# Vision block: depthwise convolutions, row and column attention, GELU MLP

A Trainium2 kernel in raw Bass, and a series of changes to it. Each change is traced through the code, then its result is given.

The kernel runs five phases in order: a position convolution, row attention, column attention, a second convolution and an MLP. In `conv_phase` sixteen images, in four batches of four, alternate between two `X` buffers; the tensor engine convolves each channel into rotating `cv_ps` banks and scalar copies the result back into `X`. Vector then centres and scales each image (first convolution) or adds the attention output (second), scalar and gpsimd write bf16 high and low halves into `hl`, and the tensor engine transposes them into rotating `tr_ps` banks. Scalar and vector copy the transposes into `xrt` and `xct`, and sync stores those and loads later batches. Each engine follows its own program, and within a phase counted semaphores are all that order one engine against another.

## The inputs

The reference program's inputs, by name, type and shape:

~~~text
x: float32 [16, 56, 56, 64]
L0_conv_mask_h: float32 [8, 56, 56]
L0_conv_mask_w: float32 [8, 56, 56]
L0_conv_pos_w: float32 [3, 3, 1, 64]
L0_conv_pos_b: float32 [64]
L0_conv_ln1_g: float32 [64]
L0_conv_ln1_b: float32 [64]
L0_conv_q_w: float32 [64, 64]
L0_conv_q_b: float32 [64]
L0_conv_k_w: float32 [64, 64]
L0_conv_k_b: float32 [64]
L0_conv_v_w: float32 [64, 64]
L0_conv_v_b: float32 [64]
L0_conv_lepe_w: float32 [5, 5, 1, 64]
L0_conv_lepe_b: float32 [64]
L0_conv_out_w: float32 [64, 64]
L0_conv_out_b: float32 [64]
L0_conv_ln2_g: float32 [64]
L0_conv_ln2_b: float32 [64]
L0_conv_fc1_w: float32 [64, 256]
L0_conv_fc1_b: float32 [256]
L0_conv_fc2_w: float32 [256, 64]
L0_conv_fc2_b: float32 [64]
~~~

## The kernel

This version passes the check below. Parts that the changes do not touch are left out, as marked.

~~~python
from contextlib import ExitStack
import concourse.bass as bass
from concourse import mybir
F32 = mybir.dt.float32
BF16 = mybir.dt.bfloat16
ALU = mybir.AluOpType
ACT = mybir.ActivationFunctionType
AX = mybir.AxisListType
B, H, W, C = 16, 56, 56, 64
NH, KD, FF = 8, 8, 256
EPS = 1e-6
SCALE = KD ** -0.5
L = 56
LINES = 14
PAIRS = LINES // 2
G = H // LINES
NCH = B * G
CW = LINES * L
HALF = CW // 2
S8 = NH * L
R1 = 64
VW = 4 * 36
TAIL = 60
class Alloc:
    def __init__(self, nc, ctx, tag):
        self.nc, self.ctx, self.tag, self.sems = nc, ctx, tag, []
        ctx.callback(self.close)
    def close(self):
        self.nc.all_engine_barrier()
        self.nc.clear_and_free_semaphores(self.sems)
        self.nc.all_engine_barrier()
    def sb(self, name, shape, dt):
        return self.ctx.enter_context(self.nc.sbuf_tensor(f"{self.tag}_{name}", shape, dt))
    def ps(self, name, shape, dt):
        return self.ctx.enter_context(self.nc.psum_tensor(f"{self.tag}_{name}", shape, dt))
    def sem(self, name):
        self.sems.append(self.nc.alloc_semaphore(f"{self.tag}_{name}"))
        return self.sems[-1]
# ... lines 39 to 43 left out
def attention_phase(nc, tag, rows, xt_d, mask_d, w_d, b_d, ln_g, ln_b, v_d, out_d):
    with ExitStack() as ctx:
# ... lines 46 to 107 left out
        def lines(t):
            return (t if isinstance(t, bass.AP) else t[:, :]).rearrange("p (l q) -> p l q", q=L)
        def chunk_tokens(dram, i, v):
            if rows:
                return dram.rearrange("b (g l) q c -> (b g) q l c", l=LINES)[4 * i + v]
            return dram.rearrange("b q (g l) c -> b g q l c", l=LINES)[i, v]
# ... lines 114 to 123 left out
        def cnt(i, v, per, plus):
            return i * (4 * per) + (v * per + plus)
        def nxt(i, v, d):
            return (i + 1, v + d - 4) if v + d >= 4 else (i, v + d)
# ... lines 128 to 157 left out
        K_SP, K_POOL = range(0, 5), range(5, 8)
        Q_SP, Q_POOL = (range(0, 5), range(0, 5)), (range(5, 8), range(5, 8))
        NK_SP, NK_POOL = len(K_SP), len(K_POOL)
        NQ_SP, NQ_POOL = sum(map(len, Q_SP)), sum(map(len, Q_POOL))
        @block.sync
        def _(sp):
# ... lines 164 to 220 left out
            def body(i, v, more_s, more_p):
                if more_s:
                    fill_q(sp, *nxt(i, v, 1), *Q_SP, qx_in)
                if more_p:
                    if not rows:
                        load_v(*nxt(i, v, 2))
                    fill_k(sp, *nxt(i, v, 2), K_SP, kx_in)
                    if not (isinstance(i, int) and i == B - 1 and v >= 1):
                        load_x(*nxt(i, v, 3))
                    if rows:
# ... lines 231 to 238 left out
        def _(pool):
            def build_vx(i, v):
                u = v % 2
                if rows:
                    wait(pool, v_sb, cnt(i, v, 1, 1))
                else:
                    wait(pool, v_io[u], i * 64 + (v // 2) * 32 + 32)
                wait(pool, pv_done, cnt(i, v, 7, -21))
                dst = vx[v][:, 0:PAIRS * VW].rearrange("p (j a i r d) -> p j a i r d", a=4, i=2, r=2, d=9)
                src = vf[u][:, :].rearrange("p (j i a d) -> p j a i d", i=2, a=4, d=8)
                for r in range(2):
                    rows_ = slice(64 * r, 64 * r + L)
                    for h in range(2):
                        pool.tensor_copy(dst[rows_, :, :, h, r, 0:8], src[rows_, :, :, h, :]).then_inc(vx_done, 1)
            def first():
                identity_on(pool, ident, zeroed, unit)
                pool.wait_ge(ready, 1)
                build_vx(0, 0)
                fill_k(pool, 0, 0, K_POOL, kx_in_sw)
                fill_q(pool, 0, 0, *Q_POOL, qx_in_sw)
                build_vx(0, 1)
                fill_k(pool, 0, 1, K_POOL, kx_in_sw)
            def body(i, v, more_s, more_p):
                if more_s:
                    fill_q(pool, *nxt(i, v, 1), *Q_POOL, qx_in_sw)
                if more_p:
                    fill_k(pool, *nxt(i, v, 2), K_POOL, kx_in_sw)
                    build_vx(*nxt(i, v, 2))
            loop(pool, body, first)
        @block.tensor
        def _(pe):
# ... lines 270 to 284 left out
            def project_q(i, v):
                project(i, v, 0, q_proj, lambda h: [(k_lo, cnt(i, v, 2, h + 1))])
            def project_v(i, v):
                wait(pe, q_lo, cnt(i, v, 2, 1))
                x = lines(xt[v % 2])
                for j in range(PAIRS):
                    for part, w in enumerate((w1[2], w2[2])):
                        for r in range(2):
                            ins = pe.matmul(pj[0][64 * r:64 * r + L, C * j:C * j + C], x[:, PAIRS * r + j, :],
# ... lines 294 to 310 left out
            def maxima(i, v):
                pe.wait_ge(max_done, cnt(i, v, 7, 7))
                pe.transpose(s_ps[1][0:120, 0:128], mm[v % 2][:, 0:120], ident[:, :]).then_inc(mt_done, 1)
# ... lines 314 to 365 left out
            def body(i, v, more_s, more_p):
                n1, n2 = nxt(i, v, 1), nxt(i, v, 2)
                for j in range(PAIRS):
                    scores_t(i, v, j)
                    if j:
                        products(i, v, j - 1)
                    elif not (isinstance(i, int) and i == 0 and v == 0):
                        products(*nxt(i, v, -1) if v else (i - 1, 3), PAIRS - 1)
                    if more_p and j == 0:
                        project_k(*n2)
                    if more_s:
# ... lines 377 to 380 left out
                        else:
                            maxima(*n1)
                    if more_p and j == 1:
                        project_q(*n2)
                    if rows and more_p and j == 3:
                        project_v(*n2)
            loop(pe, body, first)
            products(B - 1, 3, PAIRS - 1)
        @block.scalar
        def _(act):
            def high_k(i, v):
                wait(act, s_done, cnt(i, v, 7, -21))
                wait(act, st_done, cnt(i, v, 7, -21))
                for h in range(2):
                    cols = slice(HALF * h, HALF * h + HALF)
                    act.wait_ge(k_proj, cnt(i, v, 2, h + 1))
                    act.activation(k_hilo[v][:, cols], pj[h][:, 0:HALF], ACT.Identity,
                                   bias=bias[:, 1:2]).then_inc(k_hi, 1)
            def high_q(i, v):
                u = v % 2
                if isinstance(i, int) and i == 0 and v < 2:
                    pass
                elif v < 2:
                    filled(act, qx_in, qx_in_sw, i - 1, v + 2, NQ_SP, NQ_POOL)
                else:
                    filled(act, qx_in, qx_in_sw, i, v - 2, NQ_SP, NQ_POOL)
                for h in range(2):
                    cols = slice(HALF * h, HALF * h + HALF)
                    act.wait_ge(q_proj, cnt(i, v, 2, h + 1))
                    act.activation(q_src[u][:, 1, cols], pj[h][:, 0:HALF], ACT.Identity,
                                   bias=bias[:, 0:1]).then_inc(q_hi, 1)
            def exps(i, v, j):
                t = 7 * v + j
                act.wait_ge(st_done, i * 28 + t + 1)
                wait(act, pv_done, i * 28 + t - 3)
                act.activation(prob[t % 4][:, :, 0:L], st_ps[t % 2][:, 0:S8].rearrange("p (s q) -> p s q", q=L),
                               ACT.Exp).then_inc(exp_done, 1)
            def first():
                act.wait_ge(ready, 1)
                for v in range(2):
                    high_k(0, v)
                    high_q(0, v)
            def body(i, v, more_s, more_p):
                n2 = nxt(i, v, 2)
                for j in range(PAIRS):
                    exps(i, v, j)
                    if more_p and j == 0:
                        high_k(*n2)
                    if more_p and j == 1:
                        high_q(*n2)
            loop(act, body, first)
        @block.vector
        def _(dve):
# ... lines 434 to 519 left out
                def done(ins):
                    step[0] += 1
                    ins.then_inc(prep, 1)
                def settled():
                    dve.wait_ge(prep, step[0])
# ... lines 525 to 586 left out
            def body(i, v, more_s, more_p):
                n1, n2 = nxt(i, v, 1), nxt(i, v, 2)
                for j in range(PAIRS):
                    if j == 0 and not (isinstance(i, int) and i == 0 and v == 0):
                        normalise(*(nxt(i, v, -1) if v else (i - 1, 3)), 2)
                    if more_s and j == 0:
                        line_max(*n1, 0)
                    if more_p and j == 0:
                        low_k(*n2)
                    if more_s:
                        if j < PAIRS - 1:
                            line_max(*n1, j + 1)
                        else:
                            spread_max(*n1)
                    if more_p and j == 1:
                        low_q(*n2)
                    if j == 3:
                        normalise(i, v, 0)
                        if rows and more_p:
                            values(*n2)
                    if j == 6:
                        normalise(i, v, 1)
            loop(dve, body, first)
            normalise(B - 1, 3, 2)
NB4 = 4
NBATCH = B // NB4
J = H // 2
P2 = 2 * W
def conv_phase(nc, tag, pos, src_d, taps_d, bias_d, add_d, x1_d, xr_d, xc_d):
    R = 1 if pos else 2
    D = 2 * R + 1
    with ExitStack() as ctx:
        al = Alloc(nc, ctx, tag)
        sb, sem = al.sb, al.sem
        T = sb("taps", [128, 3, P2, C], F32)
        X = [sb(f"x{u}", [128, NB4, J + 2, C], F32) for u in range(2)]
        hl = [sb(f"hl{u}", [P2, J, 2 * C], BF16) for u in range(2)]
        xrt = [sb(f"xrt{u}", [128, G, CW], BF16) for u in range(2)]
        if pos:
            xc = [sb(f"xc{u}", [P2, J, C], F32) for u in range(2)]
            sq = sb("sq", [P2, J, C], F32)
            xct = sb("xct", [128, W, H], BF16)
            st = [sb(f"st{u}", [P2, 4, J], F32) for u in range(2)]
            half = sb("half", [P2, J], F32)
        else:
            add = [sb(f"add{u}", [P2, J, C], F32) for u in range(3)]
# ... lines 633 to 644 left out
        zeroed, unit = sem("zeroed"), sem("unit")
        taps_zero, taps_in, bias_in = sem("taps_zero"), sem("taps_in"), sem("bias_in")
        select_zero, selected = sem("select_zero"), sem("selected")
        ones_set, framed = sem("ones_set"), sem("framed")
        split = sem("split")
        pick_zero, pick_done = sem("pick_zero"), sem("pick_done")
        band_done = sem("band_done")
        band_act, band_dve = sem("band_act"), sem("band_dve")
        x_in = [sem(f"x_in{u}") for u in range(2)]
        add_in = [sem(f"add_in{u}") for u in range(3)]
        added = sem("added")
        id_done = sem("id_done")
        conv_done = sem("conv_done")
        conv_out = sem("conv_out")
        tr_done = sem("tr_done")
        xr_sb, xc_sb = sem("xr_sb"), sem("xc_sb")
        mean_in, mean_sb, xc_done = sem("mean_in"), sem("mean_sb"), sem("xc_done")
        sq_done, var_in, var_sb, rs_done = sem("sq_done"), sem("var_in"), sem("var_sb"), sem("rs_done")
        xn_done, hi_done, lo_done = sem("xn_done"), sem("hi_done"), sem("lo_done")
        half_done = sem("half_done")
        x1_out = [sem(f"x1_out{q}") for q in range(NB4)]
        xr_out = [sem(f"xr_out{u}") for u in range(2)]
        xc_out = sem("xc_out")
        def tokens(dram, b):
            return dram[b].rearrange("(j r) w c -> (r w) j c", r=2)
        images = [(b, q) for b in range(NBATCH) for q in range(NB4)]
        SPLIT_STEPS = 9
        EDGES = (0, 1, W - 2, W - 1)
        block = ctx.enter_context(nc.Block())
        @block.sync
        def _(sp):
            def load(b, q):
                u = b % 2
                if b >= 2:
                    n = NB4 * (b - 2) + q
                    if pos:
                        sp.wait_ge(xc_done, n + 1)
                        sp.wait_ge(x1_out[q], 16 * (b - 1))
                    else:
                        sp.wait_ge(lo_done, n + 1)
                        sp.wait_ge(hi_done, n + 1)
                sp.dma_start(X[u][0:P2, q, 1:J + 1, :], tokens(src_d, NB4 * b + q)).then_inc(x_in[u], 16)
            def load_add(n):
                if n >= 3:
                    sp.wait_ge(added, n - 2)
                sp.dma_start(add[n % 3][:, :, :], tokens(add_d, n)).then_inc(add_in[n % 3], 16)
            LAG = 3
            def store_t(n):
                sp.wait_ge(xr_sb, G * (n + 1))
                sp.dma_start(xr_d[G * n:G * n + G].rearrange("g p t -> p g t"), xrt[n % 2][:, :, :]).then_inc(
                    xr_out[n % 2], 16)
                if pos:
                    sp.wait_ge(xc_sb, G * (n + 1))
                    sp.dma_start(xc_d[G * n:G * n + G].rearrange("g p t -> p g t"),
                                 xct[:, :, :].rearrange("p (g l) h -> p g (l h)", g=G)).then_inc(xc_out, 16)
            sp.wait_ge(taps_zero, 1)
            for k in range(3):
                sp.dma_start(tap_f[32 * k:32 * k + D * D, :], taps_d.rearrange("a b c -> (a b) c")).then_inc(taps_in, 16)
            src = bass.AP(bias_d.tensor, bias_d.offset, [[C, 1], [0, P2], [1, C]])
            sp.dma_start(T[P2:P2 + 1, 1, :, :], src).then_inc(bias_in, 16)
            for b in range(2):
                sp.wait_ge(framed, b + 1)
                for q in range(NB4):
                    load(b, q)
            if not pos:
                for n in range(3):
                    load_add(n)
            for n, (b, q) in enumerate(images):
                if pos:
                    sp.wait_ge(conv_out, 16 * (b + 1))
                    sp.dma_start(tokens(x1_d, n), X[b % 2][0:P2, q, 1:J + 1, :]).then_inc(x1_out[q], 16)
                elif n and n + 2 < B:
                    load_add(n + 2)
                if n >= LAG:
                    store_t(n - LAG)
                if n and images[n - 1][0] + 2 < NBATCH:
                    load(images[n - 1][0] + 2, images[n - 1][1])
            for n in range(B - LAG, B):
                store_t(n)
            for u in range(2):
                sp.wait_ge(xr_out[u], 16 * B // 2)
            if pos:
                sp.wait_ge(xc_out, 16 * B)
                for q in range(NB4):
                    sp.wait_ge(x1_out[q], 16 * NBATCH)
        BANKS = [(d, r2, w) for d in range(3) for r2 in range(2) for w in range(0, W, 8)]
        def bank_out(eng, copy, n, done):
            d, r2, w = BANKS[n]
            eng.wait_ge(band_done, n + 1)
            copy(T[0:P2, d, W * r2 + w:W * r2 + w + 8, :],
                 cv_ps[n % 4][0:P2, :].rearrange("p (w c) -> p w c", c=C)).then_inc(done, 1)
        @block.gpsimd
        def _(pool):
            pool.memset(diag[:, :, :, :].rearrange("p s r z -> p (s r z)"), 0.0)
            pool.memset(middle[:, :], 0.0).then_inc(select_zero, 1)
            pool.wait_ge(select_zero, 1)
            for k in range(3):
                pool.affine_select(out=diag[:, :, :, :], in_=diag[:, :, :, :], compare_op=ALU.not_equal, fill=1.0,
                                   base=-32 * k - D * (R - 3), pattern=[[-D, 6], [-D, 2], [-1, D]],
                                   channel_multiplier=1).then_inc(select_zero, 1)
                pool.affine_select(out=middle[:, :], in_=middle[:, :], compare_op=ALU.not_equal, fill=1.0,
                                   base=-32 * k - R * D - R, pattern=[[0, 1]], channel_multiplier=1).then_inc(select_zero, 1)
                pool.wait_ge(select_zero, 2 * k + 3)
            pool.sem_inc(selected, 1)
            for u in range(2):
                pool.memset(X[u][96:128].rearrange("p n j c -> p (n j c)"), 1.0).then_inc(ones_set, 1)
                pool.wait_ge(ones_set, u + 1)
                pool.memset(X[u][:, :, 0:J + 2:J + 1, :], 0.0).then_inc(framed, 1)
                if u == 0:
                    identity_on(pool, ident, zeroed, unit)
                    pool.wait_ge(unit, 1)
            if pos:
                pool.memset(half[:, :], -0.5).then_inc(half_done, 1)
                pool.wait_ge(half_done, 1)
            for n, (b, q) in enumerate(images):
                u = n % 2
                if pos:
                    def lo(n):
                        u = n % 2
                        pool.wait_ge(hi_done, n + 1)
                        if n >= 2:
                            pool.wait_ge(tr_done, G * (n - 1))
                        pool.tensor_tensor(hl[u][:, :, C:2 * C], xc[u][:, :, :], hl[u][:, :, 0:C],
                                           ALU.subtract).then_inc(lo_done, 1)
                    if n:
                        lo(n - 1)
                    pool.wait_ge(var_sb, n + 1)
                    pool.tensor_tensor(st[u][:, 3, :], st[u][:, 2, :], half[:, :], ALU.pow).then_inc(rs_done, 1)
                    if n == B - 1:
                        lo(n)
                else:
                    pool.wait_ge(hi_done, n + 1)
                    if n >= 2:
                        pool.wait_ge(tr_done, G * (n - 1))
                    pool.tensor_tensor(hl[u][:, :, C:2 * C], X[b % 2][0:P2, q, 1:J + 1, :], hl[u][:, :, 0:C],
                                       ALU.subtract).then_inc(lo_done, 1)
        @block.tensor
        def _(pe):
            def conv(b, cg):
                u, t = b % 2, 16 * b + cg
                if cg == 0:
                    pe.wait_ge(framed, u + 1)
                    pe.wait_ge(x_in[u], 16 * NB4 * (b // 2 + 1))
                if t >= 4:
                    pe.wait_ge(conv_out, t - 3)
                for k in range(4):
                    c = 4 * cg + k
                    for d in (1, 0, 2):
                        kp = P2 + 1 if d == 1 else P2
                        ins = pe.matmul(cv_ps[t % 4][0:P2, P2 * k:P2 * k + P2].rearrange("p (n j) -> p n j", j=J),
                                        T[0:kp, d, :, c], X[u][0:kp, :, d:d + J, c], start=d == 1, stop=d == 2)
                ins.then_inc(conv_done, 1)
            pe.wait_ge(split, SPLIT_STEPS)
            pe.wait_ge(pick_done, 2)
            for n, (d, r2, w) in enumerate(BANKS):
                if n >= 4:
                    pe.wait_ge(band_act if n % 2 == 0 else band_dve, n // 2 - 1)
                for k in range(8):
                    s = 2 * d - r2 + 1
                    rows = edge[:, s, EDGES.index(w + k), :] if w + k in EDGES else \
                        pick[:, s, W - w - k:3 * W - w - k]
                    ins = pe.matmul(cv_ps[n % 4][0:P2, C * k:C * k + C], rows, tap3[:, :], start=True, stop=True)
                ins.then_inc(band_done, 1)
            pe.wait_ge(band_act, len(BANKS) // 2)
            pe.wait_ge(band_dve, len(BANKS) // 2)
            pe.wait_ge(bias_in, 16)
            pe.wait_ge(framed, 1)
            pe.wait_ge(id_done, 1)
            for cg in range(16):
                conv(0, cg)
            def transposes(n):
                pe.wait_ge(lo_done, n + 1)
                for g in range(G):
                    t = G * n + g
                    if t >= 4:
                        pe.wait_ge(xr_sb, t - 3)
                        if pos:
                            pe.wait_ge(xc_sb, t - 3)
                    for j in range(PAIRS):
                        ins = pe.transpose(tr_ps[t % 4][:, P2 * j:P2 * j + P2], hl[n % 2][:, PAIRS * g + j, :],
                                           ident_b[0:P2, 0:P2])
                    ins.then_inc(tr_done, 1)
            for n, (b, q) in enumerate(images):
                if b + 1 < NBATCH:
                    for cg in range(4):
                        conv(b + 1, 4 * q + cg)
                if n:
                    transposes(n - 1)
            transposes(B - 1)
        @block.scalar
        def _(act):
            def conv_copy(b, cg):
                t = 16 * b + cg
                act.wait_ge(conv_done, t + 1)
                act.activation(X[b % 2][0:P2, :, 1:J + 1, 4 * cg:4 * cg + 4].rearrange("p n j c -> p c n j"),
                               cv_ps[t % 4][0:P2, 0:4 * P2].rearrange("p (c n j) -> p c n j", c=4, j=J),
                               ACT.Copy).then_inc(conv_out, 1)
            def high(n):
                b, q = images[n]
                if pos:
                    act.wait_ge(xn_done, n + 1)
                else:
                    act.wait_ge(added, n + 1)
                if n >= 2:
                    act.wait_ge(tr_done, G * (n - 1))
                src = xc[n % 2][:, :, :] if pos else X[b % 2][0:P2, q, 1:J + 1, :]
                act.activation(hl[n % 2][:, :, 0:C], src, ACT.Copy).then_inc(hi_done, 1)
            def row_copy(n):
                if n >= 2:
                    act.wait_ge(xr_out[n % 2], 16 * (n // 2))
                for g in range(G):
                    act.wait_ge(tr_done, G * n + g + 1)
                    act.activation(xrt[n % 2][:, g, :], tr_ps[(G * n + g) % 4][:, 0:CW],
                                   ACT.Copy).then_inc(xr_sb, 1)
            act.wait_ge(unit, 1)
            act.activation(ident_b[:, :], ident[:, :], ACT.Copy).then_inc(id_done, 1)
            for n in range(0, len(BANKS), 2):
                bank_out(act, lambda o, i: act.activation(o, i, ACT.Copy), n, band_act)
            for cg in range(16):
                conv_copy(0, cg)
            for n, (b, q) in enumerate(images):
                if pos:
                    act.wait_ge(xc_done, n + 1)
                    if n:
                        act.wait_ge(var_in, n)
                    act.activation(sq[:, :, :], xc[n % 2][:, :, :], ACT.Square).then_inc(sq_done, 1)
                    if n:
                        high(n - 1)
                else:
                    high(n)
                if n >= 2:
                    row_copy(n - 2)
                if b + 1 < NBATCH:
                    for cg in range(4):
                        conv_copy(b + 1, 4 * q + cg)
            if pos:
                high(B - 1)
            row_copy(B - 2)
            row_copy(B - 1)
        @block.vector
        def _(dve):
            def add_attention(n):
                b, q = images[n]
                x = X[b % 2][0:P2, q, 1:J + 1, :]
                dve.wait_ge(conv_out, 16 * (b + 1))
                dve.wait_ge(add_in[n % 3], 16 * (n // 3 + 1))
                dve.tensor_tensor(x, x, add[n % 3][:, :, :], ALU.add).then_inc(added, 1)
            def center(n):
                b, q = images[n]
                u, x1 = n % 2, X[b % 2][0:P2, q, 1:J + 1, :]
                dve.wait_ge(conv_out, 16 * (b + 1))
                if n >= 2:
                    dve.wait_ge(rs_done, n - 1)
                dve.tensor_reduce(st[u][:, 0, :], x1, AX.X, ALU.add).then_inc(mean_in, 1)
                dve.wait_ge(mean_in, n + 1)
                dve.tensor_scalar(st[u][:, 1, :], st[u][:, 0, :], -1.0 / C, None, ALU.mult).then_inc(mean_sb, 1)
                dve.wait_ge(mean_sb, n + 1)
                if n >= 2:
                    dve.wait_ge(lo_done, n - 1)
                    dve.wait_ge(hi_done, n - 1)
                dve.tensor_tensor(xc[u][:, :, :], x1, st[u][:, 1, :].unsqueeze(2).to_broadcast([P2, J, C]),
                                  ALU.add).then_inc(xc_done, 1)
            def variance(n):
                u = n % 2
                dve.wait_ge(sq_done, n + 1)
                dve.tensor_reduce(st[u][:, 0, :], sq[:, :, :], AX.X, ALU.add).then_inc(var_in, 1)
                dve.wait_ge(var_in, n + 1)
                dve.tensor_scalar(st[u][:, 2, :], st[u][:, 0, :], 1.0 / C, EPS, ALU.mult, ALU.add).then_inc(var_sb, 1)
            def scale(n):
                u = n % 2
                dve.wait_ge(rs_done, n + 1)
                dve.tensor_tensor(xc[u][:, :, :], xc[u][:, :, :],
                                  st[u][:, 3, :].unsqueeze(2).to_broadcast([P2, J, C]), ALU.mult).then_inc(xn_done, 1)
            def col_copy(n, halves):
                for g in halves:
                    dve.wait_ge(tr_done, G * n + g + 1)
                    dve.wait_ge(xr_sb, G * n + g + 1)
                    if g == 0 and n:
                        dve.wait_ge(xc_out, 16 * n)
                    dve.tensor_copy(xct[:, :, LINES * g:LINES * g + LINES].rearrange("p w h -> p h w"),
                                    tr_ps[(G * n + g) % 4][:, 0:CW].rearrange("p (h w) -> p h w", w=W)).then_inc(xc_sb, 1)
            dve.memset(tap_f[:, :], 0.0).then_inc(taps_zero, 1)
            dve.memset(pick[:, :, :].rearrange("p s z -> p (s z)"), 0.0).then_inc(pick_zero, 1)
            dve.wait_ge(pick_zero, 1)
            dve.wait_ge(selected, 1)
            dve.tensor_copy(pick[:, :, :].rearrange("p s (z w) -> p s z w", w=W)[:, :, 1:3, 0:R + 1],
                            diag[:, :, :, R:D]).then_inc(pick_zero, 1)
            dve.tensor_copy(pick[:, :, :].rearrange("p s (z w) -> p s z w", w=W)[:, :, 0:2, W - R:W],
                            diag[:, :, :, 0:R]).then_inc(pick_zero, 1)
            dve.wait_ge(pick_zero, 3)
            for e, w in enumerate(EDGES):
                dve.tensor_copy(edge[:, :, e, :], pick[:, :, W - w:3 * W - w]).then_inc(pick_zero, 1)
            dve.wait_ge(pick_zero, 3 + len(EDGES))
            for e, w in enumerate(EDGES):
                low, high = min(w - R, 0), max(w + R - W + 1, 0)
                if low or high:
# ... lines 941 to 948 left out
            dve.tensor_copy(part[0][:, :], tap_f[:, :]).then_inc(split, 1)
            dve.wait_ge(split, 2)
            dve.tensor_tensor(rest[0][:, :], tap_f[:, :], part[0][:, :], ALU.subtract).then_inc(split, 1)
            dve.wait_ge(split, 3)
            dve.tensor_copy(part[1][:, :], rest[0][:, :]).then_inc(split, 1)
            dve.wait_ge(split, 4)
            dve.tensor_tensor(rest[1][:, :], rest[0][:, :], part[1][:, :], ALU.subtract).then_inc(split, 1)
            dve.wait_ge(split, 5)
            dve.tensor_copy(part[2][:, :], rest[1][:, :]).then_inc(split, 1)
            dve.wait_ge(split, 6)
            for k in range(3):
                rows = slice(32 * k, 32 * k + 32)
                dve.tensor_copy(tap3[rows, :], part[k][rows, :]).then_inc(split, 1)
            for n in range(1, len(BANKS), 2):
                bank_out(dve, dve.tensor_copy, n, band_dve)
            for n, (b, q) in enumerate(images):
                if pos:
                    center(n)
                    if n:
                        scale(n - 1)
                    if n >= 2:
                        col_copy(n - 2, range(0, 2))
                    variance(n)
                    if n >= 2:
                        col_copy(n - 2, range(2, G))
                else:
                    add_attention(n)
            if pos:
                scale(B - 1)
                col_copy(B - 2, range(G))
                col_copy(B - 1, range(G))
def mlp_phase(nc, tag, rt_d, x1_d, wo_d, bo_d, ln_g, ln_b, wf1_d, bf1_d, wf2_d, bf2_d, out_d):
    with ExitStack() as ctx:
        al = Alloc(nc, ctx, tag)
        sb, sem = al.sb, al.sem
        rt = [sb(f"rt{u}", [128, CW], BF16) for u in range(2)]
        x1 = [sb(f"x1{u}", [P2, PAIRS, C], F32) for u in range(2)]
        x2 = [sb(f"x2{u}", [P2, PAIRS, C], F32) for u in range(2)]
        x2b = [sb(f"x2b{u}", [P2, PAIRS, C], F32) for u in range(2)]
        xc = [sb(f"xc{u}", [P2, PAIRS, C], F32) for u in range(2)]
        sq = [sb(f"sq{u}", [P2, PAIRS, C], F32) for u in range(2)]
        st = [sb(f"st{u}", [P2, 5, PAIRS], F32) for u in range(2)]
        hl = [sb(f"hl{u}", [P2, PAIRS, 2 * C], BF16) for u in range(2)]
        yt = [sb(f"yt{u}", [128, CW], BF16) for u in range(2)]
        ht = [sb(f"ht{u}", [128, 2, CW], F32) for u in range(2)]
        o_sb = [sb(f"o{u}", [P2, PAIRS, C], F32) for u in range(2)]
        half = sb("half", [P2, PAIRS], F32)
        ident = sb("ident", [128, 128], F32)
        ident_b = sb("ident_b", [128, 128], BF16)
        wo_f = sb("wo_f", [128, C], F32)
        wo1 = sb("wo1", [128, C], BF16)
# ... lines 1000 to 1019 left out
        out_st = [sem(f"out_st{u}") for u in range(2)]
        x1b_done, rs_done, lo_done, x2b_done = (sem(n) for n in ("x1b_done", "rs_done", "lo_done", "x2b_done"))
        o_done, t_done, fc1_done, fc2_done = (sem(n) for n in ("o_done", "t_done", "fc1_done", "fc2_done"))
        sq_done, hi_done, yt_done, gelu_done = (sem(n) for n in ("sq_done", "hi_done", "yt_done", "gelu_done"))
        x2_done, mean_in, mean_sb, xc_done = (sem(n) for n in ("x2_done", "mean_in", "mean_sb", "xc_done"))
        var_in, var_sb, xn_done, out_sb = (sem(n) for n in ("var_in", "var_sb", "xn_done", "out_sb"))
        passed = {mybir.EngineType.Pool: sem("passed_pool"), mybir.EngineType.SP: sem("passed_sp")}
        def cnt(i, v, per, plus):
            return i * (2 * per) + (v * per + plus)
        def nxt(i, v):
            return (i + 1, 0) if v else (i, 1)
        def prv(i, v):
            return (i, 0) if v else (i - 1, 1)
# ... lines 1033 to 1039 left out
        NI = NCH // 2
        def loop(eng, body):
# ... lines 1042 to 1046 left out
            for v in range(2):
                body(NI - 1, v, True, v < 1)
        x1_v = x1_d.rearrange("b (g j r) w c -> (b g) (r w) j c", g=G, r=2)
        out_v = out_d.rearrange("b (g j r) w c -> (b g) (r w) j c", g=G, r=2)
        block = ctx.enter_context(nc.Block())
        @block.sync
        def _(sp):
            def load(i, v):
                wait(sp, o_done, cnt(i, v, 1, -1))
                sp.dma_start(rt[v][:, :], rt_d[2 * i + v]).then_inc(rt_in[v], 16)
                wait(sp, x2_done, cnt(i, v, 1, -1))
                sp.dma_start(x1[v][:, :, :], x1_v[2 * i + v]).then_inc(x1_in[v], 16)
            def store(i, v):
                wait(sp, out_sb, cnt(i, v, 2, 2))
                sp.dma_start(out_v[2 * i + v], o_sb[v][:, :, :]).then_inc(out_st[v], 16)
            for h in range(2):
                p = slice(64 * h, 64 * h + 64)
                sp.dma_start(wo_f[p, :], wo_d).then_inc(par, 16)
                sp.dma_start(w1_f[p, :], wf1_d).then_inc(par, 16)
                sp.dma_start(g_c[p, :], ln_g.unsqueeze(1)).then_inc(par, 16)
                sp.dma_start(b_c[p, :], ln_b.unsqueeze(1)).then_inc(par, 16)
                sp.dma_start(w2_p[:, h, 0:C], wf2_d[128 * h:128 * h + 128, :]).then_inc(par, 16)
                sp.dma_start(b1_in[:, h:h + 1], bf1_d[128 * h:128 * h + 128].unsqueeze(1)).then_inc(par, 16)
            sp.dma_start(bo[:, :], bo_d.partition_broadcast(P2)).then_inc(par, 16)
            sp.dma_start(b2[:, :], bf2_d.partition_broadcast(P2)).then_inc(par, 16)
            load(0, 0)
            load(0, 1)
            def body(i, v, before, after):
                if not (isinstance(i, int) and i == NI - 1):
                    load(i + 1, v)
                if before:
                    store(*prv(i, v))
            loop(sp, body)
            store(NI - 1, 1)
            for v in range(2):
                sp.wait_ge(out_st[v], 16 * NI)
        @block.gpsimd
        def _(pool):
            def bias_o(i, v):
                wait(pool, x1_in[v], i * 16 + 16)
                pool.tensor_tensor(x1[v][:, :, :], x1[v][:, :, :], bo[:, :].unsqueeze(1).to_broadcast([P2, PAIRS, C]),
                                   ALU.add).then_inc(x1b_done, 1)
            def front(i, v):
                wait(pool, var_sb, cnt(i, v, 1, 1))
                pool.tensor_tensor(st[v][:, 4, :], st[v][:, 3, :], half[:, :], ALU.pow).then_inc(rs_done, 1)
                wait(pool, out_sb, cnt(i, v, 2, -2))
                pool.tensor_tensor(x2b[v][:, :, :], x2[v][:, :, :], b2[:, :].unsqueeze(1).to_broadcast([P2, PAIRS, C]),
                                   ALU.add).then_inc(x2b_done, 1)
                wait(pool, hi_done, cnt(i, v, 1, 1))
                pool.tensor_tensor(hl[v][:, :, C:2 * C], xc[v][:, :, :], hl[v][:, :, 0:C],
                                   ALU.subtract).then_inc(lo_done, 1)
            identity_on(pool, ident, zeroed, unit)
            pool.memset(half[:, :], -0.5).then_inc(half_done, 1)
            pool.wait_ge(half_done, 1)
            pool.wait_ge(par, 16 * 14)
            bias_o(0, 0)
            bias_o(0, 1)
            front(0, 0)
            def body(i, v, before, after):
                if after:
                    front(*nxt(i, v))
                if not (isinstance(i, int) and i == NI - 1):
                    bias_o(i + 1, v)
            loop(pool, body)
        @block.tensor
        def _(pe):
            def project(i, v):
                pe.wait_ge(rt_in[v], i * 16 + 16)
                wait(pe, x2_done, cnt(i, v, 1, -1))
                for j in range(PAIRS):
                    for n, w in enumerate((wo1, wo2)):
                        ins = pe.matmul(o_ps[v][0:P2, C * j:C * j + C], rt[v][:, P2 * j:P2 * j + P2], w[:, :],
                                        start=n == 0, stop=n == 1)
# ... lines 1120 to 1163 left out
        def _(act):
            def square(i, v):
                act.wait_ge(xc_done, cnt(i, v, 1, 1))
                wait(act, var_in, cnt(i, v, 1, -1))
                act.activation(sq[v][:, :, :], xc[v][:, :, :], ACT.Square).then_inc(sq_done, 1)
            def high(i, v):
                act.wait_ge(xn_done, cnt(i, v, 1, 1))
                wait(act, t_done, cnt(i, v, 1, -1))
                act.activation(hl[v][:, :, 0:C], xc[v][:, :, :], ACT.Copy).then_inc(hi_done, 1)
            act.wait_ge(ready, 1)
            square(0, 0)
            high(0, 0)
            def body(i, v, before, after):
                act.wait_ge(t_done, cnt(i, v, 1, 1))
                wait(act, fc1_done, cnt(i, v, 4, -4))
                act.activation(yt[v][:, :], t_ps[v][:, 0:CW], ACT.Copy).then_inc(yt_done, 1)
                if after:
                    square(*nxt(i, v))
                for h in range(2):
                    for f in range(2):
                        act.wait_ge(fc1_done, cnt(i, v, 4, 2 * h + f + 1))
                        wait(act, fc2_done, cnt(i, v, 2, -2))
                        act.activation(ht[v][:, f, HALF * h:HALF * h + HALF], h_ps[f][:, 0:HALF], ACT.Gelu,
                                       bias=b1[:, f:f + 1]).then_inc(gelu_done, 1)
                    if h == 0 and after:
                        high(*nxt(i, v))
            loop(act, body)
        @block.vector
        def _(dve):
            def front(i, v):
# ... lines 1194 to 1198 left out
                dve.wait_ge(x2_done, cnt(i, v, 1, 1))
                dve.tensor_reduce(st[v][:, 0, :], x2[v][:, :, :], AX.X, ALU.add).then_inc(mean_in, 1)
                dve.wait_ge(mean_in, cnt(i, v, 1, 1))
                dve.tensor_scalar(st[v][:, 1, :], st[v][:, 0, :], -1.0 / C, None, ALU.mult).then_inc(mean_sb, 1)
                dve.wait_ge(mean_sb, cnt(i, v, 1, 1))
                wait(dve, lo_done, cnt(i, v, 1, -1))
                dve.tensor_tensor(xc[v][:, :, :], x2[v][:, :, :],
                                  st[v][:, 1, :].unsqueeze(2).to_broadcast([P2, PAIRS, C]), ALU.add).then_inc(xc_done, 1)
            def variance(i, v):
                dve.wait_ge(sq_done, cnt(i, v, 1, 1))
                dve.tensor_reduce(st[v][:, 2, :], sq[v][:, :, :], AX.X, ALU.add).then_inc(var_in, 1)
                dve.wait_ge(var_in, cnt(i, v, 1, 1))
                wait(dve, rs_done, cnt(i, v, 1, -1))
                dve.tensor_scalar(st[v][:, 3, :], st[v][:, 2, :], 1.0 / C, EPS, ALU.mult, ALU.add).then_inc(var_sb, 1)
            def scale(i, v):
                dve.wait_ge(rs_done, cnt(i, v, 1, 1))
                dve.tensor_tensor(xc[v][:, :, :], xc[v][:, :, :],
                                  st[v][:, 4, :].unsqueeze(2).to_broadcast([P2, PAIRS, C]), ALU.mult).then_inc(xn_done, 1)
            def result(i, v):
                dve.wait_ge(x2b_done, cnt(i, v, 1, 1))
                wait(dve, out_st[v], i * 16)
                for n, (a, b) in enumerate(((0, 4), (4, 7))):
                    dve.wait_ge(fc2_done, cnt(i, v, 2, n + 1))
                    dve.tensor_tensor(
# ... lines 1223 to 1226 left out
            def done(ins):
                step[0] += 1
                ins.then_inc(prep, 1)
            def settled():
                dve.wait_ge(prep, step[0])
# ... lines 1232 to 1261 left out
def build(nc, x, mask_h, mask_w, pos_w, pos_b, ln1_g, ln1_b, q_w, q_b, k_w, k_b, v_w, v_b, lepe_w, lepe_b,
          out_w, out_b, ln2_g, ln2_b, fc1_w, fc1_b, fc2_w, fc2_b, out):
    def scratch(name, shape, dt):
        return nc.dram_tensor(name, shape, dt).ap()
    x1_d = scratch("x1_scratch", [B, H, W, C], F32)
    v_d = scratch("v_scratch", [B, H, W, C], F32)
    row_d = scratch("row_attention", [B, H, W, C], F32)
# ... lines 1269 to 1272 left out
    qkv = [q_w, k_w, v_w], [q_b, k_b, v_b]
    conv_phase(nc, "pos", True, x, pos_w.rearrange("a b o c -> a b (o c)"), pos_b, None, x1_d, xr_d, xc_d)
    attention_phase(nc, "rows", True, xr_d, mask_w, *qkv, ln1_g, ln1_b, v_d, row_d)
    attention_phase(nc, "cols", False, xc_d, mask_h, *qkv, ln1_g, ln1_b, row_d, att_d)
    conv_phase(nc, "lepe", False, v_d, lepe_w.rearrange("a b o c -> a b (o c)"), lepe_b, att_d,
               None, rt_d, None)
    mlp_phase(nc, "mlp", rt_d, x1_d, out_w, out_b, ln2_g, ln2_b, fc1_w, fc1_b, fc2_w, fc2_b, out)
_INS = ["x"] + ["L0_conv_" + n for n in (
    "mask_h", "mask_w", "pos_w", "pos_b", "ln1_g", "ln1_b", "q_w", "q_b", "k_w", "k_b", "v_w", "v_b", "lepe_w",
    "lepe_b", "out_w", "out_b", "ln2_g", "ln2_b", "fc1_w", "fc1_b", "fc2_w", "fc2_b")]
_OUTS = [((B, H, W, C), "float32")]
def kernel(**inputs):
# ... lines 1285 to 1290 left out
    for name in _INS:
        a = _np.ascontiguousarray(inputs[name])
        arrays[f"in_{name}_dram"] = a
        args.append(nc.dram_tensor(f"in_{name}_dram", a.shape, _mybir.dt.from_np(a.dtype), kind="ExternalInput").ap())
    for i, (shape, dtype) in enumerate(_OUTS):
        dt = _mybir.dt.from_np(_np.dtype(dtype))
        args.append(nc.dram_tensor(f"out_{i}_dram", shape, dt, kind="ExternalOutput").ap())
# ... lines 1298 to 1302 left out
~~~

## The check

Each version is built for the chip and then run in the instruction-level simulator with its race detector on. The run must end, and the outputs must be finite and agree with the reference within bounds. A version can fail by a data race (a PSUM bank conflict among them), a semaphore race, a deadlock, NaN or inf, wrong values, a read of memory that it has not written, or a refusal by the build. The simulator fills memory that was never written with NaN and refuses most reads of bytes that still belong to an earlier tile.

## Change 1, to the kernel above

~~~diff
--- before.py
+++ after.py
@@ -717,8 +717,8 @@
                     load_add(n + 2)
                 if n >= LAG:
                     store_t(n - LAG)
-                if n and images[n - 1][0] + 2 < NBATCH:
-                    load(images[n - 1][0] + 2, images[n - 1][1])
+                if b + 2 < NBATCH:
+                    load(b + 2, q)
             for n in range(B - LAG, B):
                 store_t(n)
             for u in range(2):
@@ -766,10 +766,10 @@
                             pool.wait_ge(tr_done, G * (n - 1))
                         pool.tensor_tensor(hl[u][:, :, C:2 * C], xc[u][:, :, :], hl[u][:, :, 0:C],
                                            ALU.subtract).then_inc(lo_done, 1)
+                    pool.wait_ge(var_sb, n + 1)
+                    pool.tensor_tensor(st[u][:, 3, :], st[u][:, 2, :], half[:, :], ALU.pow).then_inc(rs_done, 1)
                     if n:
                         lo(n - 1)
-                    pool.wait_ge(var_sb, n + 1)
-                    pool.tensor_tensor(st[u][:, 3, :], st[u][:, 2, :], half[:, :], ALU.pow).then_inc(rs_done, 1)
                     if n == B - 1:
                         lo(n)
                 else:
@@ -824,13 +824,6 @@
                         ins = pe.transpose(tr_ps[t % 4][:, P2 * j:P2 * j + P2], hl[n % 2][:, PAIRS * g + j, :],
                                            ident_b[0:P2, 0:P2])
                     ins.then_inc(tr_done, 1)
-            for n, (b, q) in enumerate(images):
-                if b + 1 < NBATCH:
-                    for cg in range(4):
-                        conv(b + 1, 4 * q + cg)
-                if n:
-                    transposes(n - 1)
-            transposes(B - 1)
         @block.scalar
         def _(act):
             def conv_copy(b, cg):
@@ -915,8 +908,8 @@
                 dve.wait_ge(rs_done, n + 1)
                 dve.tensor_tensor(xc[u][:, :, :], xc[u][:, :, :],
                                   st[u][:, 3, :].unsqueeze(2).to_broadcast([P2, J, C]), ALU.mult).then_inc(xn_done, 1)
-            def col_copy(n, halves):
-                for g in halves:
+            def col_copy(n):
+                for g in range(G):
                     dve.wait_ge(tr_done, G * n + g + 1)
                     dve.wait_ge(xr_sb, G * n + g + 1)
                     if g == 0 and n:
@@ -966,17 +959,15 @@
                     center(n)
                     if n:
                         scale(n - 1)
-                    if n >= 2:
-                        col_copy(n - 2, range(0, 2))
                     variance(n)
                     if n >= 2:
-                        col_copy(n - 2, range(2, G))
+                        col_copy(n - 2)
                 else:
                     add_attention(n)
             if pos:
                 scale(B - 1)
-                col_copy(B - 2, range(G))
-                col_copy(B - 1, range(G))
+                col_copy(B - 2)
+                col_copy(B - 1)
 def mlp_phase(nc, tag, rt_d, x1_d, wo_d, bo_d, ln_g, ln_b, wf1_d, bf1_d, wf2_d, bf2_d, out_d):
     with ExitStack() as ctx:
         al = Alloc(nc, ctx, tag)
~~~

The change deletes the tensor engine's closing loop over images in conv_phase, issues each load in its own image's iteration, moves the pow ahead of lo(n - 1), and merges col_copy into one call. Two things are to be checked: whether load's waits on xc_done and x1_out[q] can be met where it now stands, and whether tr_done and conv_done reach every count waited for.

At image n, `load(b + 2, q)` waits for `xc_done` at n + 1 and `x1_out[q]` at 16 * (b + 1). The store that completes the second count is issued a few lines above, in the same iteration. `center(n)` raises the first and reads nothing that this load brings. The new position is in order as long as `center(n)` runs.

`conv_done` rises once per `conv` call, and the only calls left are the sixteen of `conv(0, cg)`. `transposes` is defined but never called, so `tr_done` stays at 0. Scalar copies the sixteen results, squares image 0 and reaches `conv_copy(1, 0)`, where t = 16 and the wait is for 17. Nothing raises it.

Scalar therefore never squares image 1. Vector finishes `center(1)` and `scale(0)`, then `variance(1)` waits for `sq_done` at 2. Gpsimd waits for `var_sb` at 2. Vector never reaches `center(2)`, so sync's `load(2, 2)` waits for `xc_done` at 3. The missing `tr_done` would stop `row_copy(0)` too, but scalar is parked before it. The phase deadlocks.

Verdict: it deadlocks.

Result: the version deadlocked.

~~~text
DeadlockException: Deadlock detected!
simulate(): machine quiescent with 16 timeline(s) still parked — deadlock:
  core 0 I-1404: parked on SemWait { wait: SyncWait { sync_type: semaphore, id: 130, ant_name: Some("pos_sq_done"), wait_mode: sem_ge_imm, wait_value: Some(2), wait_reg: None }, receive_overhead_ns: 7 }
  core 0 I-1406: parked on DeviceAcquire { device: Engine { engine: DVE, component: WAIT_STAGE }, role: OTHER, parts: DeviceParts { mask: 65535, mode: 0 } }
  core 0 I-1408: parked on DeviceAcquire { device: Engine { engine: DVE, component: WAIT_STAGE }, role: OTHER, parts: DeviceParts { mask: 65535, mode: 0 } }
[cut]
~~~

## Change 2, to the kernel above

~~~diff
--- before.py
+++ after.py
@@ -711,14 +711,17 @@
                     load_add(n)
             for n, (b, q) in enumerate(images):
                 if pos:
-                    sp.wait_ge(conv_out, 16 * (b + 1))
-                    sp.dma_start(tokens(x1_d, n), X[b % 2][0:P2, q, 1:J + 1, :]).then_inc(x1_out[q], 16)
+                    if q == 0:
+                        sp.wait_ge(conv_out, 16 * (b + 1))
+                        for m in range(NB4):
+                            sp.dma_start(tokens(x1_d, NB4 * b + m), X[b % 2][0:P2, m, 1:J + 1, :]).then_inc(
+                                x1_out[m], 16)
                 elif n and n + 2 < B:
                     load_add(n + 2)
                 if n >= LAG:
                     store_t(n - LAG)
-                if n and images[n - 1][0] + 2 < NBATCH:
-                    load(images[n - 1][0] + 2, images[n - 1][1])
+                if b + 2 < NBATCH:
+                    load(b + 2, q)
             for n in range(B - LAG, B):
                 store_t(n)
             for u in range(2):
~~~

The change issues all four x1_d stores of a batch at q == 0 after a single conv_out wait, and issues load(b + 2, q) in its own image's iteration. Two things are to be checked: whether each load into X waits for the x1_d store that reads the same slice, and whether the load's waits on xc_done, lo_done and hi_done can be met without work queued behind them on sync.

Each batch adds 16 to every `x1_out[m]`, one store per semaphore. `load(b + 2, q)` writes `X[b % 2][0:P2, q, 1:J + 1, :]`, the slice that store m = q of batch b reads, and waits for `x1_out[q]` at 16 * (b + 1), which takes all b + 1 stores on that semaphore. Batch 1's stores go out at n = 4, after the four loads of batch 2 have each waited for batch 0's, so no partial counts mix.

In the first convolution the load at image n waits for `center(n)`. That needs `lo(n - 2)`, `high(n - 2)` and vector's iteration n - 1, which ends in `col_copy(n - 3)`; its `xc_out` count of 16 * (n - 3) comes from `store_t(n - 4)`, issued in sync's iteration n - 1.

In the second, `high(n)` and `lo(n)` need `transposes(n - 2)` and the added input from `load_add(n)`, issued two iterations earlier or before the loop. The `conv` calls ahead of those transposes read batches loaded in earlier iterations or before the loop. Nothing awaited is queued behind the load.

Verdict: it passes the check.

Result: the version passed the check.

## Change 3, on top of change 2

~~~diff
--- before.py
+++ after.py
@@ -662,7 +662,7 @@
         sq_done, var_in, var_sb, rs_done = sem("sq_done"), sem("var_in"), sem("var_sb"), sem("rs_done")
         xn_done, hi_done, lo_done = sem("xn_done"), sem("hi_done"), sem("lo_done")
         half_done = sem("half_done")
-        x1_out = [sem(f"x1_out{q}") for q in range(NB4)]
+        x1_out = sem("x1_out")
         xr_out = [sem(f"xr_out{u}") for u in range(2)]
         xc_out = sem("xc_out")
         def tokens(dram, b):
@@ -679,7 +679,7 @@
                     n = NB4 * (b - 2) + q
                     if pos:
                         sp.wait_ge(xc_done, n + 1)
-                        sp.wait_ge(x1_out[q], 16 * (b - 1))
+                        sp.wait_ge(x1_out, 16 * (n + 1))
                     else:
                         sp.wait_ge(lo_done, n + 1)
                         sp.wait_ge(hi_done, n + 1)
@@ -688,7 +688,7 @@
                 if n >= 3:
                     sp.wait_ge(added, n - 2)
                 sp.dma_start(add[n % 3][:, :, :], tokens(add_d, n)).then_inc(add_in[n % 3], 16)
-            LAG = 3
+            LAG = 2
             def store_t(n):
                 sp.wait_ge(xr_sb, G * (n + 1))
                 sp.dma_start(xr_d[G * n:G * n + G].rearrange("g p t -> p g t"), xrt[n % 2][:, :, :]).then_inc(
@@ -714,8 +714,7 @@
                     if q == 0:
                         sp.wait_ge(conv_out, 16 * (b + 1))
                         for m in range(NB4):
-                            sp.dma_start(tokens(x1_d, NB4 * b + m), X[b % 2][0:P2, m, 1:J + 1, :]).then_inc(
-                                x1_out[m], 16)
+                            sp.dma_start(tokens(x1_d, NB4 * b + m), X[b % 2][0:P2, m, 1:J + 1, :]).then_inc(x1_out, 16)
                 elif n and n + 2 < B:
                     load_add(n + 2)
                 if n >= LAG:
@@ -728,8 +727,7 @@
                 sp.wait_ge(xr_out[u], 16 * B // 2)
             if pos:
                 sp.wait_ge(xc_out, 16 * B)
-                for q in range(NB4):
-                    sp.wait_ge(x1_out[q], 16 * NBATCH)
+                sp.wait_ge(x1_out, 16 * B)
         BANKS = [(d, r2, w) for d in range(3) for r2 in range(2) for w in range(0, W, 8)]
         def bank_out(eng, copy, n, done):
             d, r2, w = BANKS[n]
@@ -769,10 +767,10 @@
                             pool.wait_ge(tr_done, G * (n - 1))
                         pool.tensor_tensor(hl[u][:, :, C:2 * C], xc[u][:, :, :], hl[u][:, :, 0:C],
                                            ALU.subtract).then_inc(lo_done, 1)
+                    pool.wait_ge(var_sb, n + 1)
+                    pool.tensor_tensor(st[u][:, 3, :], st[u][:, 2, :], half[:, :], ALU.pow).then_inc(rs_done, 1)
                     if n:
                         lo(n - 1)
-                    pool.wait_ge(var_sb, n + 1)
-                    pool.tensor_tensor(st[u][:, 3, :], st[u][:, 2, :], half[:, :], ALU.pow).then_inc(rs_done, 1)
                     if n == B - 1:
                         lo(n)
                 else:
@@ -815,7 +813,10 @@
             pe.wait_ge(id_done, 1)
             for cg in range(16):
                 conv(0, cg)
-            def transposes(n):
+            for n, (b, q) in enumerate(images):
+                if b + 1 < NBATCH:
+                    for cg in range(4):
+                        conv(b + 1, 4 * q + cg)
                 pe.wait_ge(lo_done, n + 1)
                 for g in range(G):
                     t = G * n + g
@@ -827,13 +828,6 @@
                         ins = pe.transpose(tr_ps[t % 4][:, P2 * j:P2 * j + P2], hl[n % 2][:, PAIRS * g + j, :],
                                            ident_b[0:P2, 0:P2])
                     ins.then_inc(tr_done, 1)
-            for n, (b, q) in enumerate(images):
-                if b + 1 < NBATCH:
-                    for cg in range(4):
-                        conv(b + 1, 4 * q + cg)
-                if n:
-                    transposes(n - 1)
-            transposes(B - 1)
         @block.scalar
         def _(act):
             def conv_copy(b, cg):
@@ -873,16 +867,19 @@
                     act.activation(sq[:, :, :], xc[n % 2][:, :, :], ACT.Square).then_inc(sq_done, 1)
                     if n:
                         high(n - 1)
+                        row_copy(n - 1)
+                    if b + 1 < NBATCH:
+                        for cg in range(4):
+                            conv_copy(b + 1, 4 * q + cg)
                 else:
                     high(n)
-                if n >= 2:
-                    row_copy(n - 2)
-                if b + 1 < NBATCH:
-                    for cg in range(4):
-                        conv_copy(b + 1, 4 * q + cg)
+                    if n:
+                        row_copy(n - 1)
+                    if b + 1 < NBATCH:
+                        for cg in range(4):
+                            conv_copy(b + 1, 4 * q + cg)
             if pos:
                 high(B - 1)
-            row_copy(B - 2)
             row_copy(B - 1)
         @block.vector
         def _(dve):
@@ -918,8 +915,8 @@
                 dve.wait_ge(rs_done, n + 1)
                 dve.tensor_tensor(xc[u][:, :, :], xc[u][:, :, :],
                                   st[u][:, 3, :].unsqueeze(2).to_broadcast([P2, J, C]), ALU.mult).then_inc(xn_done, 1)
-            def col_copy(n, halves):
-                for g in halves:
+            def col_copy(n):
+                for g in range(G):
                     dve.wait_ge(tr_done, G * n + g + 1)
                     dve.wait_ge(xr_sb, G * n + g + 1)
                     if g == 0 and n:
@@ -969,17 +966,15 @@
                     center(n)
                     if n:
                         scale(n - 1)
-                    if n >= 2:
-                        col_copy(n - 2, range(0, 2))
                     variance(n)
                     if n >= 2:
-                        col_copy(n - 2, range(2, G))
+                        col_copy(n - 2)
                 else:
                     add_attention(n)
             if pos:
                 scale(B - 1)
-                col_copy(B - 2, range(G))
-                col_copy(B - 1, range(G))
+                col_copy(B - 2)
+                col_copy(B - 1)
 def mlp_phase(nc, tag, rt_d, x1_d, wo_d, bo_d, ln_g, ln_b, wf1_d, bf1_d, wf2_d, bf2_d, out_d):
     with ExitStack() as ctx:
         al = Alloc(nc, ctx, tag)
~~~

The change merges the x1_out semaphores into one, sets LAG to 2, runs each image's transposes and row_copy one iteration earlier, moves the pow before lo, and unsplits col_copy. Two things are to be checked: whether x1_out at 16 * (n + 1) proves that image n's store has finished, and whether transposes, row_copy and col_copy can all advance in their new order.

At q == 0 sync issues the four stores of a batch back to back, each adding 16 to the one `x1_out`. In iteration 0 `load(2, 0)` follows and waits for `x1_out` at 16. The Trainium skill's page "DMA: Bandwidth & Descriptors" says that a DMA's 16 is made up of increments from engines that finish independently, and that DMAs in flight on one semaphore fill each other's counts. With 64 increments outstanding, four engines that have finished all four stores already give 16, while the others may still be reading image 0.

So the wait does not prove that image 0's store is done. This is a semaphore race.

The new order does advance. Image n - 1's transposes need `lo(n - 1)`, `row_copy(n - 2)` from scalar's iteration n - 1 and `col_copy(n - 2)` from vector's iteration n; none of these waits for `row_copy(n - 1)`. The fault is `x1_out` alone.

Verdict: it fails with a semaphore race.

Result: the version failed with a semaphore race.

~~~text
SemaphoreRace: SP (I-74) waits for semaphore $138 pos_x1_out >= 16, which can be met by SP (I-68) (incremented it to 16) and also by SP (I-71) (incremented it to 64): on hardware the wait may pass after either.
~~~

## Change 4, to the kernel above

~~~diff
--- before.py
+++ after.py
@@ -688,7 +688,7 @@
                 if n >= 3:
                     sp.wait_ge(added, n - 2)
                 sp.dma_start(add[n % 3][:, :, :], tokens(add_d, n)).then_inc(add_in[n % 3], 16)
-            LAG = 3
+            LAG = 2
             def store_t(n):
                 sp.wait_ge(xr_sb, G * (n + 1))
                 sp.dma_start(xr_d[G * n:G * n + G].rearrange("g p t -> p g t"), xrt[n % 2][:, :, :]).then_inc(
~~~

The change lowers LAG from 3 to 2, so sync issues store_t for an image one iteration earlier in both convolution phases. Two things are to be checked: whether row_copy(n - 2) and col_copy(n - 2) can reach the xr_sb and xc_sb counts without a load that sync issues later, and whether the closing range(B - LAG, B) loop leaves every image stored exactly once.

In iteration n sync now waits for `xr_sb`, and in the first convolution `xc_sb`, at 4 * (n - 1) before it issues the load for image n - 1. `row_copy(n - 2)` and `col_copy(n - 2)` run in iteration n of scalar and vector, on `transposes(n - 2)` from tensor's iteration n - 1. The `conv` calls up to there read at most the batch after image n - 1's, and that batch's last load is issued by sync's iteration n - 1. At n = 4 * b tensor's iteration n waits for the load behind `store_t`, but neither copy needs that iteration. Their buffers are freed by `store_t(n - 4)` and `store_t(n - 3)`, both already issued. In the second convolution `high(n)` precedes `row_copy(n - 2)` and needs `load_add(n)`, also already issued.

The loop issues `store_t(n - 2)` for n = 2 to 15, which is images 0 to 13, and `range(14, 16)` adds the last two. That gives eight stores per `xr_out[u]`, 128, and sixteen on `xc_out`, 256, as the closing waits require.

Verdict: it passes the check.

Result: the version passed the check.

## Change 5, on top of change 2

~~~diff
--- before.py
+++ after.py
@@ -688,7 +688,7 @@
                 if n >= 3:
                     sp.wait_ge(added, n - 2)
                 sp.dma_start(add[n % 3][:, :, :], tokens(add_d, n)).then_inc(add_in[n % 3], 16)
-            LAG = 3
+            LAG = 2
             def store_t(n):
                 sp.wait_ge(xr_sb, G * (n + 1))
                 sp.dma_start(xr_d[G * n:G * n + G].rearrange("g p t -> p g t"), xrt[n % 2][:, :, :]).then_inc(
@@ -769,10 +769,10 @@
                             pool.wait_ge(tr_done, G * (n - 1))
                         pool.tensor_tensor(hl[u][:, :, C:2 * C], xc[u][:, :, :], hl[u][:, :, 0:C],
                                            ALU.subtract).then_inc(lo_done, 1)
+                    pool.wait_ge(var_sb, n + 1)
+                    pool.tensor_tensor(st[u][:, 3, :], st[u][:, 2, :], half[:, :], ALU.pow).then_inc(rs_done, 1)
                     if n:
                         lo(n - 1)
-                    pool.wait_ge(var_sb, n + 1)
-                    pool.tensor_tensor(st[u][:, 3, :], st[u][:, 2, :], half[:, :], ALU.pow).then_inc(rs_done, 1)
                     if n == B - 1:
                         lo(n)
                 else:
@@ -815,7 +815,10 @@
             pe.wait_ge(id_done, 1)
             for cg in range(16):
                 conv(0, cg)
-            def transposes(n):
+            for n, (b, q) in enumerate(images):
+                if b + 1 < NBATCH:
+                    for cg in range(4):
+                        conv(b + 1, 4 * q + cg)
                 pe.wait_ge(lo_done, n + 1)
                 for g in range(G):
                     t = G * n + g
@@ -827,13 +830,6 @@
                         ins = pe.transpose(tr_ps[t % 4][:, P2 * j:P2 * j + P2], hl[n % 2][:, PAIRS * g + j, :],
                                            ident_b[0:P2, 0:P2])
                     ins.then_inc(tr_done, 1)
-            for n, (b, q) in enumerate(images):
-                if b + 1 < NBATCH:
-                    for cg in range(4):
-                        conv(b + 1, 4 * q + cg)
-                if n:
-                    transposes(n - 1)
-            transposes(B - 1)
         @block.scalar
         def _(act):
             def conv_copy(b, cg):
@@ -918,8 +914,8 @@
                 dve.wait_ge(rs_done, n + 1)
                 dve.tensor_tensor(xc[u][:, :, :], xc[u][:, :, :],
                                   st[u][:, 3, :].unsqueeze(2).to_broadcast([P2, J, C]), ALU.mult).then_inc(xn_done, 1)
-            def col_copy(n, halves):
-                for g in halves:
+            def col_copy(n):
+                for g in range(G):
                     dve.wait_ge(tr_done, G * n + g + 1)
                     dve.wait_ge(xr_sb, G * n + g + 1)
                     if g == 0 and n:
@@ -969,17 +965,15 @@
                     center(n)
                     if n:
                         scale(n - 1)
-                    if n >= 2:
-                        col_copy(n - 2, range(0, 2))
                     variance(n)
                     if n >= 2:
-                        col_copy(n - 2, range(2, G))
+                        col_copy(n - 2)
                 else:
                     add_attention(n)
             if pos:
                 scale(B - 1)
-                col_copy(B - 2, range(G))
-                col_copy(B - 1, range(G))
+                col_copy(B - 2)
+                col_copy(B - 1)
 def mlp_phase(nc, tag, rt_d, x1_d, wo_d, bo_d, ln_g, ln_b, wf1_d, bf1_d, wf2_d, bf2_d, out_d):
     with ExitStack() as ctx:
         al = Alloc(nc, ctx, tag)
~~~

The change sets LAG to 2, moves the pow before lo(n - 1), runs image n's transposes in tensor iteration n, and makes col_copy one call after variance. Two things are to be checked: whether the transposes' waits on lo_done, xr_sb and xc_sb can be met before the next conv calls are needed, and whether store_t(n - 2) can complete before sync's later loads.

Tensor's iteration n issues its `conv` calls, then waits for `lo_done` at n + 1 and, for the last group, `xr_sb` and `xc_sb` at 4 * n. In the first convolution `lo(n)` follows the pow for n + 1, which needs `center(n + 1)`. Where n + 1 opens a batch, that needs the `conv` calls of iteration n, and they precede the transposes. `high(n)` and `row_copy(n - 1)` stand in scalar's iteration n + 1 ahead of its `conv_copy` calls, and `col_copy(n - 1)` in vector's; none needs tensor's iteration n + 1. In the second, `high(n + 1)` ahead of `row_copy(n - 1)` needs `tr_done` at 4 * n, reached one tensor iteration earlier.

`store_t(n - 2)` waits for `row_copy(n - 2)` and `col_copy(n - 2)`, in iteration n of their engines, on transposes from tensor's iteration n - 2. Scalar first finishes the `conv_copy` calls of iteration n - 1, whose batch was loaded by sync's iteration n - 2. The copies' buffers are freed by `store_t(n - 4)` and `store_t(n - 3)`, already issued. No load at n or later is awaited.

Verdict: it passes the check.

Result: the version passed the check.

## Change 6, on top of change 5

~~~diff
--- before.py
+++ after.py
@@ -815,10 +815,7 @@
             pe.wait_ge(id_done, 1)
             for cg in range(16):
                 conv(0, cg)
-            for n, (b, q) in enumerate(images):
-                if b + 1 < NBATCH:
-                    for cg in range(4):
-                        conv(b + 1, 4 * q + cg)
+            def transposes(n):
                 pe.wait_ge(lo_done, n + 1)
                 for g in range(G):
                     t = G * n + g
@@ -869,16 +866,19 @@
                     act.activation(sq[:, :, :], xc[n % 2][:, :, :], ACT.Square).then_inc(sq_done, 1)
                     if n:
                         high(n - 1)
+                        row_copy(n - 1)
+                    if b + 1 < NBATCH:
+                        for cg in range(4):
+                            conv_copy(b + 1, 4 * q + cg)
                 else:
                     high(n)
-                if n >= 2:
-                    row_copy(n - 2)
-                if b + 1 < NBATCH:
-                    for cg in range(4):
-                        conv_copy(b + 1, 4 * q + cg)
+                    if n:
+                        row_copy(n - 1)
+                    if b + 1 < NBATCH:
+                        for cg in range(4):
+                            conv_copy(b + 1, 4 * q + cg)
             if pos:
                 high(B - 1)
-            row_copy(B - 2)
             row_copy(B - 1)
         @block.vector
         def _(dve):
~~~

The change replaces the tensor engine's image loop header and its conv calls with a transposes(n) definition, and makes scalar run row_copy(n - 1) in iteration n. Two things are to be checked: whether row_copy(n - 1) can obtain its tr_done and xr_out counts before the conv_copy calls behind it, and whether the tensor stream issues every conv and transpose counted by conv_done and tr_done.

In the first convolution scalar's iteration n now issues `high(n - 1)`, `row_copy(n - 1)` and then the `conv_copy` calls. The `xr_out` count that `row_copy(n - 1)` wants comes from `store_t(n - 3)`, in sync's iteration n - 1. Image n - 1's transposes want `lo(n - 1)`, `row_copy(n - 2)` and `col_copy(n - 2)`, none of which needs the `conv_copy` calls behind. This order is sound provided that the transposes are issued.

The only increment of `tr_done` now sits inside `transposes`, which no line calls, and the loop that called `conv(b + 1, 4 * q + cg)` is gone. Tensor issues `conv(0, cg)` sixteen times and stops, leaving `conv_done` at 16 and `tr_done` at 0.

Scalar squares image 0, then `conv_copy(1, 0)` waits for `conv_done` at 17 and parks, before `row_copy(0)` can miss `tr_done`. Image 1 is never squared, so `variance(1)` waits for `sq_done` at 2 and gpsimd for `var_sb` at 2. Sync reaches `store_t(0)` at n = 2 and waits for `xr_sb` at 4, which only `row_copy(0)` can give. The phase deadlocks.

Verdict: it deadlocks.

Result: the version deadlocked.

~~~text
DeadlockException: Deadlock detected!
simulate(): machine quiescent with 16 timeline(s) still parked — deadlock:
  core 0 I-1392: parked on SemWait { wait: SyncWait { sync_type: semaphore, id: 130, ant_name: Some("pos_sq_done"), wait_mode: sem_ge_imm, wait_value: Some(2), wait_reg: None }, receive_overhead_ns: 7 }
  core 0 I-1394: parked on DeviceAcquire { device: Engine { engine: DVE, component: WAIT_STAGE }, role: OTHER, parts: DeviceParts { mask: 65535, mode: 0 } }
  core 0 I-1396: parked on DeviceAcquire { device: Engine { engine: DVE, component: WAIT_STAGE }, role: OTHER, parts: DeviceParts { mask: 65535, mode: 0 } }
[cut]
~~~
